# A change to a kernel

A Trainium2 kernel in raw Bass. Each change is traced through the code before it is run; then its result is given, and at the end why.

## The inputs

From the reference program:

~~~python
kernel_name = 'mk_decoder_preln_d2_seqx_r4_0ae1ba'
~~~

The reference program's inputs, by name, type and shape:

~~~text
x: float32 [2, 1024, 256]
ctx_1024: float32 [2, 77, 256]
mask_BxS2_bf0: bool [2, 77]
L0_attn_norm_w: float32 [256]
L0_attn_W_in: float32 [1024, 256]
L0_attn_conv_w: float32 [512, 1, 4]
L0_attn_conv_b: float32 [512]
L0_attn_W_x: float32 [192, 512]
L0_attn_W_dt: float32 [512, 64]
L0_attn_b_dt: float32 [512]
L0_attn_A_log: float32 [512, 64]
L0_attn_Dp: float32 [512]
L0_attn_W_out: float32 [256, 512]
L0_xattn_W_q: float32 [256, 256]
L0_xattn_W_k: float32 [256, 256]
L0_xattn_W_v: float32 [256, 256]
L0_xattn_W_o: float32 [256, 256]
L0_ffn_ln1_w: float32 [256]
L0_ffn_ln1_b: float32 [256]
L0_ffn_ln2_w: float32 [256]
L0_ffn_ln2_b: float32 [256]
L0_ffn_conv_w: float32 [256, 1, 3]
L0_ffn_attn_w: float32 [256, 768]
L0_ffn_proj_w: float32 [256, 256]
L0_ffn_router_w: float32 [256, 4]
L0_ffn_expert_wv: float32 [4, 256, 2048]
L0_ffn_expert_proj: float32 [4, 1024, 256]
L1_attn_w_qkv: float32 [768, 256]
L1_attn_w_proj: float32 [256, 256]
L1_attn_b_proj: float32 [256]
L1_xattn_W: float32 [256, 256]
L1_xattn_b: float32 [256]
L1_ffn_W1: float32 [1024, 256]
L1_ffn_b1: float32 [1024]
L1_ffn_W2: float32 [256, 1024]
L1_ffn_b2: float32 [256]
~~~

## The kernel

This version passes the check below. Parts that the changes do not touch are left out, as marked.

~~~python
from contextlib import ExitStack
import concourse.bass as bass
from concourse import mybir
F32 = mybir.dt.float32
BF16 = mybir.dt.bfloat16
I32 = mybir.dt.int32
ALU = mybir.AluOpType
ACT = mybir.ActivationFunctionType
AX = mybir.AxisListType
P = 128
B, T, D = 2, 1024, 256
N = B * T
C = D // P
W = 512
NCH = N // W
CPB = T // W
DI, DS, DC, DR = 512, 64, 4, 64
CI = DI // P
PAIR = 2
DB = P // PAIR
G, NB = DS // PAIR, DI // DB
QT = W // P
H, DK = 16, 16
S2 = 77
E_, FF = 4, 1024
TAPS = 3
EPS = 1e-5
# ... lines 28 to 33 left out
class Signal:
    def __init__(self, sem):
        self.sem, self.base = sem, 0
    def at(self, k):
        return self.base + k
    def passed(self, k):
        self.base += k
class Core:
    def __init__(self, nc, ctx):
        self.nc, self.ctx, self.signals, self.names = nc, ctx, {}, 0
    def sb(self, name, shape, dt=F32, ctx=None):
        self.names += 1
        return (ctx or self.ctx).enter_context(self.nc.sbuf_tensor(f"{name}_{self.names}", shape, dt))
    def sig(self, name):
        if name not in self.signals:
            self.signals[name] = Signal(self.ctx.enter_context(self.nc.semaphore(name)))
        return self.signals[name]
def spread(ap, k):
    p, n = ap.shape
    return ap.rearrange("p (a n) -> p a n", a=1).broadcast_to([p, k, n])
def load(k, pairs):
    moved = k.sig("moved")
    with k.nc.Block() as block:
        @block.sync
        def _(sp):
            for dst, src in pairs:
# ... lines 60 to 71 stand in the diff
        r0 = k.sb("norm_r0", [P, NCH, W], ctx=ctx)
        r0sq = k.sb("norm_r0sq", [P, NCH, W], ctx=ctx)
        rstd = k.sb("norm_rstd", [P, NCH, W], ctx=ctx)
        first = k.sb("norm_first", [P, 1], ctx=ctx)
        block = ctx.enter_context(nc.Block())
        body = dst if centre else src
        VAR = NCH
        BY_POOL = NCH // 2
        def chunk(t, c):
            return t[:, :, c * W:(c + 1) * W]
        if loads:
            moved = k.sig("moved")
            @block.sync
            def _(sp):
                for to, source in loads:
                    sp.dma_start(to, source).then_inc(moved.sem, 16)
                for to, source in later:
                    sp.dma_start(to, source).then_inc(later_in.sem, 16)
                sp.wait_ge(moved.sem, moved.at(16 * len(loads)))
        @block.tensor
        def _(pe):
            def means(c):
                for b in range(C):
                    mm = pe.matmul(ps[:, c, :], k.inv[:, :], src[:, b, c * W:(c + 1) * W],
                                   start=(b == 0), stop=(b == C - 1))
                mm.then_inc(mean_ready.sem, 1)
            def variances(c):
                pe.wait_ge(squared.sem, squared.at(c + 1))
                for b in range(C):
                    mm = pe.matmul(ps[:, VAR + c, :], k.inv[:, :], sq[:, c, b, :], start=(b == 0), stop=(b == C - 1))
                mm.then_inc(var_ready.sem, 1)
            for c in range(NCH + 1):
                if centre and c < NCH:
# ... lines 105 to 110 stand in the diff
                dve.wait_ge(mean_ready.sem, mean_ready.at(c + 1))
                dve.tensor_tensor(chunk(dst, c), chunk(src, c), spread(ps[:, c, :], C),
                                  ALU.subtract).then_inc(centred.sem, 1)
            def invert(c):
                dve.wait_ge(var_ready.sem, var_ready.at(c + 1))
                dve.wait_ge(root_squared.sem, root_squared.at(c + 1))
                dve.scalar_tensor_tensor(rstd[:, c, :], ps[:, VAR + c, :], float(eps), r0sq[:, c, :],
                                         ALU.add, ALU.mult).then_inc(newton.sem, 1)
                dve.wait_ge(newton.sem, newton.at(c + 1))
                dve.wait_ge(halved.sem, halved.at(c + 1))
                dve.scalar_tensor_tensor(rstd[:, c, :], rstd[:, c, :], 3.0, r0[:, c, :], ALU.subtract, ALU.mult)\
                   .then_inc(rstd_ready.sem, 1)
            def scale(c):
                dve.wait_ge(rstd_ready.sem, rstd_ready.at(c + 1))
                dve.tensor_tensor(chunk(dst, c), chunk(body, c), spread(rstd[:, c, :], C),
                                  ALU.mult).then_inc(scaled_dve.sem, 1)
            for c in range(NCH + 2):
                if centre and c < NCH:
                    centre_chunk(c)
                if c >= 2:
# ... lines 131 to 136 stand in the diff
                if centre:
                    act.wait_ge(centred.sem, centred.at(c + 1))
                act.activation(sq[:, c, :, :], chunk(body, c), ACT.Square).then_inc(squared.sem, 1)
            def root(c):
                act.wait_ge(var_ready.sem, var_ready.at(c + 1))
                act.activation(r0[:, c, :], ps[:, VAR + c, :], ACT.Abs_reciprocal_sqrt,
                               bias=k.eps[:, 0:1] if eps == EPS else k.eps[:, 1:2]).then_inc(root_ready.sem, 1)
# ... lines 144 to 147 left out
            def affine_chunk(c):
                if c < BY_POOL:
                    act.wait_ge(scaled.sem, scaled.at(c + 1))
                else:
                    act.wait_ge(scaled_dve.sem, scaled_dve.at(c - BY_POOL + 1))
                for b in range(C):
                    x = dst[:, b, c * W:(c + 1) * W]
                    act.activation(x, x, ACT.Identity, scale=weight[:, b:b + 1],
                                   bias=bias[:, b:b + 1] if bias is not None else 0.0).then_inc(normed.sem, 1)
            act.activation(first[:], k.eps[:, 0:1], ACT.Abs_reciprocal_sqrt).then_inc(root_ready.sem, 1)
            for c in range(NCH + 1):
                if c < NCH:
                    square(c)
                if c:
                    root(c - 1)
# ... lines 163 to 168 stand in the diff
                pool.memset(to, value).then_inc(filled.sem, 1)
                pool.wait_ge(filled.sem, filled.at(n + 1))
            for c in range(BY_POOL):
                pool.wait_ge(rstd_ready.sem, rstd_ready.at(c + 1))
                if not centre:
                    pool.wait_ge(squared.sem, squared.at(c + 1))
                pool.tensor_tensor(chunk(dst, c), chunk(body, c), spread(rstd[:, c, :], C),
                                   ALU.mult).then_inc(scaled.sem, 1)
            pool.wait_ge(scaled.sem, scaled.at(BY_POOL))
        ctx.pop_all().close()
    if centre:
        mean_ready.passed(NCH)
        centred.passed(NCH)
    for s in (squared, var_ready, root_squared, newton, halved, rstd_ready):
        s.passed(NCH)
    root_ready.passed(NCH + 1)
    scaled.passed(BY_POOL)
    scaled_dve.passed(NCH - BY_POOL)
    if affine:
        normed.passed(NCH * C)
# ... lines 189 to 198 stand in the diff
        self.attended, self.pairs, self.fetches = attended, pairs, fetches
def project(k, tiles, banks=8, pending=None, beside=()):
    nc, ps = k.nc, k.ps
    own = len(tiles)
    if pending:
        tiles = tiles + pending.tiles
    summed = k.sig("summed")
    taken = {"act": k.sig("taken_act"), "dve": k.sig("taken_dve")}
    followed, went_by = k.sig("followed"), k.sig("went_by")
    done = {"act": 0, "dve": 0}
    count = []
    for t in tiles:
        done[t.engine] += 1
        count.append(done[t.engine])
    with nc.Block() as block:
        @block.tensor
        def _(pe):
            for n, t in enumerate(tiles):
                if n >= banks:
                    old = tiles[n - banks]
                    pe.wait_ge(taken[old.engine].sem, taken[old.engine].at(count[n - banks]))
                if n >= own:
                    pe.wait_ge(pending.attended.sem, pending.attended.at(2 * pending.needs[n - own]))
                for i, (lhs, rhs) in enumerate(t.products):
                    mm = pe.matmul(ps[0:t.rows, n % banks, 0:t.cols], lhs, rhs, start=(i == 0),
                                   stop=(i == len(t.products) - 1))
                mm.then_inc(summed.sem, 1)
        def take_all(eng, name):
            for n, t in enumerate(tiles):
                if pending and name == "dve" and n == min(own, banks):
                    pending.normalise(eng)
                if t.engine == name:
                    eng.wait_ge(summed.sem, summed.at(n + 1))
                    t.take(eng, ps[0:t.rows, n % banks, 0:t.cols]).then_inc(taken[name].sem, 1)
                    if t.then:
                        eng.wait_ge(taken[name].sem, taken[name].at(count[n]))
                        t.then(eng).then_inc(followed.sem, 1)
        @block.scalar
        def _(act):
            take_all(act, "act")
        @block.vector
        def _(dve):
            for n, step in enumerate(beside):
                if n:
                    dve.wait_ge(went_by.sem, went_by.at(n))
                step(dve).then_inc(went_by.sem, 1)
            take_all(dve, "dve")
        if pending:
            @block.sync
            def _(sp):
                pending.fetch(sp)
    summed.passed(len(tiles))
    went_by.passed(len(beside))
    followed.passed(sum(1 for t in tiles if t.then))
    for name in taken:
        taken[name].passed(done[name])
# ... lines 255 to 259 left out
def copy_to(dst, func=ACT.Copy, scale=1.0):
    return lambda eng, bank: eng.activation(dst, bank, func, scale=scale)
def dve_copy_to(dst):
    return lambda eng, bank: eng.tensor_copy(dst, bank)
def steps(k, name, ops):
    chain = k.sig(name)
    with k.nc.Block() as block:
        def run(eng, mine):
            for n, (who, call) in enumerate(ops):
                if who == mine:
                    if n:
                        eng.wait_ge(chain.sem, chain.at(n))
                    call(eng).then_inc(chain.sem, 1)
            eng.wait_ge(chain.sem, chain.at(len(ops)))
        @block.vector
        def _(dve):
            run(dve, "dve")
        @block.scalar
        def _(act):
            run(act, "act")
        @block.gpsimd
        def _(pool):
            run(pool, "pool")
    chain.passed(len(ops))
# ... lines 284 to 298 left out
def mamba(k, a):
    X = k.X
    with ExitStack() as ctx:
        room = [k.sb(n, [P, QT, NB, PAIR, DB], ctx=ctx) for n in ("dbu_even", "dbu_odd")]
        flat = [r[:, :, :, :, :].rearrange("p a b c d -> p (a b c d)") for r in room]
        XN = flat[0].rearrange("p (c n) -> p c n", c=C)
# ... lines 305 to 310 left out
        norm(k, X, XN, loads=weights + [(w_out[:], a["w_out"]), (vec[:], a["mamba_vec"]), (A[:], a["a_log"]),
                                        (rms_w[:], a["rms_w"])])
        add_into(k, X, XN)
        norm(k, XN, XN, centre=False, eps=EPS_F32, weight=rms_w)
# ... lines 315 to 319 left out
    at = [sum(sizes[:n]) for n in range(4)]
# ... lines 321 to 324 left out
def mamba_batch(k, b, a, room, flat, w, w_out, vec, A, diag, ctx):
    X = k.X
# ... lines 327 to 342 left out
    tiles = []
    for h in range(CPB):
        for m in range(C):
            prods = [(w_out[:, c, m * P:(m + 1) * P], zs[:, c, h * W:(h + 1) * W]) for c in range(CI)]
# ... lines 347 to 349 left out
def scan_inputs(k, b, flat, xn, w, vec, A, diag, zs, du_t, b_t, near, first_dbu, ctx):
    nc, ps = k.nc, k.ps
# ... lines 352 to 361 left out
    summed, taken, taken_dve = k.sig("summed"), k.sig("taken_act"), k.sig("taken_dve")
# ... lines 363 to 377 left out
        return tile[0] == "C" or tile[0] == "du" and tile[1] == 1
# ... lines 379 to 381 left out
    def bank(tile):
        return ps[:, index[tile] % 8, :]
    def softplus(dve, h):
        cols = slice(h * W, (h + 1) * W)
        x, e = delta[:, :, cols], e_[:, h]
        n = h * SOFT
        for f, (_, b) in enumerate(LOG1P_PAIRS):
# ... lines 389 to 391 left out
            dve.scalar_tensor_tensor(poly[:], square[:, (h * PAIRS + f) % ROOM], b, poly[:] if f else e,
                                     ALU.add, ALU.mult).then_inc(soft.sem, 1)
        dve.wait_ge(soft.sem, soft.at(n + PAIRS))
        dve.scalar_tensor_tensor(poly[:], e, LOG1P_REAL, poly[:], ALU.add, ALU.mult).then_inc(soft.sem, 1)
        dve.wait_ge(soft.sem, soft.at(n + PAIRS + 1))
        dve.wait_ge(taken.sem, taken.at(take_no["delta", h, CI - 1]))
        dve.scalar_tensor_tensor(x, poly[:], LOG1P_LEAD, x, ALU.mult, ALU.add).then_inc(soft.sem, 1)
        dve.wait_ge(soft.sem, soft.at(n + PAIRS + 2))
        dve.wait_ge(u_stored.sem, u_stored.at(16 * (h + 1)))
        dve.tensor_tensor(u[:, :, cols], x, u[:, :, cols], ALU.mult).then_inc(soft.sem, 1)
    with nc.Block() as block:
        @block.tensor
        def _(pe):
            if b:
                pe.wait_ge(again.sem, again.at(16 * 4))
            for n, (kind, h, m) in enumerate(order):
                if n >= 8:
                    old = order[n - 8]
                    sem = taken_dve if by_dve(old) else taken
                    pe.wait_ge(sem.sem, sem.at(take_no[old]))
# ... lines 412 to 417 left out
                elif kind == "delta":
                    if m == 0:
                        pe.wait_ge(taken.sem, taken.at(take_no["low", h, 0]))
# ... lines 421 to 430 left out
                else:
                    o, rows = (DR + DS, DS) if kind == "C" else (0, P)
# ... lines 433 to 437 left out
                mm.then_inc(summed.sem, 1)
        @block.scalar
        def _(act):
            def take(kind, h, m, dst, func, source=None, **kw):
                tile = (kind, h, m)
                act.wait_ge(summed.sem, summed.at(index[tile] + 1))
                act.activation(dst, bank(tile) if source is None else source, func, **kw).then_inc(taken.sem, 1)
# ... lines 445 to 455 left out
            def magnitude_of(h):
                for m in range(CI):
                    act.wait_ge(summed.sem, summed.at(index["delta", h, m] + 1))
# ... lines 459 to 463 left out
            def silu_u(h):
                for m in range(CI):
                    act.wait_ge(convolved.sem, convolved.at(h * CI + m + 1))
                    x = u[:, m, h * W:(h + 1) * W]
                    act.activation(x, x, ACT.Silu, bias=vec[:, m, DC:DC + 1]).then_inc(u_ready.sem, 1)
# ... lines 469 to 480 left out
            def first_products():
# ... lines 482 to 485 left out
                for t in range(QT):
                    act.wait_ge(taken.sem, taken.at(take_no["du", 0, t]))
# ... lines 488 to 513 left out
        def _(dve):
            def convolve(h):
                for m in range(CI):
                    x = u[:, m, h * W:(h + 1) * W]
                    dve.wait_ge(taken.sem, taken.at(take_no["xm", h, m]))
# ... lines 519 to 525 left out
            def take(tile, dst, rows=P):
                dve.wait_ge(summed.sem, summed.at(index[tile] + 1))
                dve.tensor_copy(dst, bank(tile)[0:rows, :]).then_inc(taken_dve.sem, 1)
# ... lines 529 to 538 left out
        def _(pool):
            if b == 0:
# ... lines 541 to 544 left out
                pool.tensor_scalar(A[:], A[:], -1.0, None, ALU.mult).then_inc(prepared.sem, 1)
# ... lines 546 to 559 left out
                sp.wait_ge(taken_dve.sem, taken_dve.at(take_no["C", h, 0]))
# ... lines 561 to 601 left out
def spread_delta(k, sp, b, h, to, here):
    rows = k.d_rows[b].rearrange("(b d) t -> d b t", d=DB)
    for n in range(PAIR):
        sp.dma_start(to[n * DB:(n + 1) * DB, :, :], rows[:, :, h * W:(h + 1) * W]).then_inc(here.sem, 16)
def scan(k, b, A, room, du_t, b_t, near, diag, zs, reload, ctx):
    nc, ps = k.nc, k.ps
# ... lines 608 to 621 left out
    weighed, summed, carried = k.sig("weighed"), k.sig("states_summed"), k.sig("carried")
# ... lines 623 to 626 left out
    def count(signal, q, i, per, n):
        return i * per + signal.at(q * LOOPS * per + n)
    def at(i, n):
        return slice(i + n, i + n + 1) if isinstance(i, int) else bass.ds(i + n, 1)
# ... lines 631 to 636 left out
    def product(q, i, g, n, t):
# ... lines 638 to 641 left out
        chunk = q * QT + t
        return (room[(g + 1) % 2][:, t, :, n, :], du_t[:, chunk, :].rearrange("p (b d) -> p b d", d=DB),
                b_t[:, chunk, at(i * (GB * PAIR), (g + 1) * PAIR + n)])
    with nc.Block() as block:
# ... lines 646 to 734 left out
        def _(pe):
# ... lines 736 to 754 left out
            def sums(q, i, quad):
# ... lines 756 to 760 left out
                mm.then_inc(summed.sem, 1)
# ... lines 762 to 787 left out
class Job:
    def __init__(self, q, kk, v, out):
        self.q, self.kk, self.v, self.out = q, kk, v, out
def attention(k, jobs, nk, causal, recip, lag, wo, ctx):
    nc, ps = k.nc, k.ps
# ... lines 793 to 796 left out
    for job in jobs:
        job.qx = k.sb("qx", [P, 2, C, T], ctx=ctx)
        job.kx = k.sb("kx", [P, 2, C, nk], ctx=ctx)
        job.vh = k.sb("vh", [P, GROUPS, 4, KT, 2 * DK], ctx=ctx)
# ... lines 801 to 809 left out
    def fetch_sums(queue, here, pair):
        e, qc, c = places[pair]
        cols = slice(qc * W, (qc + 1) * W)
        parts = k.o_rows[e, c, :, :, cols].rearrange("(j w) r t -> w j r t", w=2)
        queue.dma_start(jobs[e].q[:, c, cols], parts[0]).then_inc(here.sem, 16)
        queue.dma_start(recip[:, pair % SLOTS, :], parts[1]).then_inc(here.sem, 16)
    def normalise(dve, pair):
# ... lines 817 to 825 left out
        dve.tensor_tensor(x, x, inverse, ALU.mult).then_inc(attended.sem, 1)
    steps_of, ends = [], []
    for job in jobs:
# ... lines 829 to 837 left out
    with ExitStack() as c2:
# ... lines 839 to 841 left out
        def _(pe):
            def scores(s):
                job, qc, group, t, first, _, _ = steps_of[s]
# ... lines 845 to 848 left out
                for j in range(4):
                    m = 2 * s + j // 2
                    rows = slice(32 * j, 32 * j + 32)
# ... lines 852 to 860 left out
            def sums(s):
                job, qc, group, t, first, opens, closes = steps_of[s]
# ... lines 863 to 923 left out
    tiles, needs = [], []
    for e, job in enumerate(jobs):
        for h in range(CPB):
            for m in range(C):
                prods = [(wo[:, c, m * P:(m + 1) * P], job.q[:, c, h * W:(h + 1) * W]) for c in range(C)]
# ... lines 929 to 933 left out
def maxima(k, jobs, nk, causal, prob, ctx):
    nc, ps = k.nc, k.ps
# ... lines 936 to 942 left out
    NJ = len(jobs)
    fills = []
# ... lines 945 to 954 left out
    with ExitStack() as c2:
        negmax = k.sb("negmax", [P, NJ, TILES, H], ctx=c2)
        far = k.sb("negmax_far", [P, NJ, TILES, H], ctx=c2)
        rows = k.sb("max_rows", [H, NJ, T], ctx=c2)
        block = c2.enter_context(nc.Block())
        @block.scalar
        def _(act):
            for job in jobs:
                act.activation(job.qx[:, 0], job.q, ACT.Copy, scale=k.heads[:, 0:1]).then_inc(masked_act.sem, 1)
                act.activation(job.kx[:, 0], job.kk, ACT.Identity, scale=k.heads[:, 2:3],
                               bias=k.heads[:, 4:5]).then_inc(masked_act.sem, 1)
        @block.gpsimd
        def _(pool):
            pool.wait_ge(masked_act.sem, masked_act.at(2 * NJ))
            pool.wait_ge(masked_dve.sem, masked_dve.at(2 * NJ))
            for e, job in enumerate(jobs):
                pool.memset(job.vh[:], 1.0).then_inc(v_spread.sem, 1)
# ... lines 972 to 1009 left out
        def _(dve):
            for job in jobs:
                dve.tensor_scalar(job.qx[:, 1], job.q, k.heads[:, 1:2], None, ALU.mult).then_inc(masked_dve.sem, 1)
# ... lines 1013 to 1027 left out
            dve.tensor_copy(rows[:].rearrange("p e t -> p (e t)"),
                            ps[0:H, 0:NJ * CPB, :].rearrange("p a b -> p (a b)")).then_inc(copied.sem, 1)
        @block.sync
        def _(sp):
            sp.wait_ge(copied.sem, copied.at(1))
            for e, job in enumerate(jobs):
                for group in range(H // 4):
                    c, par = divmod(group, 2)
                    first = 16 * (1 - par)
                    sp.dma_start(job.qx[first:P:32, par, c, :], rows[4 * group:4 * group + 4, e, :])\
# ... lines 1038 to 1046 left out
    turned.passed(1)
    copied.passed(1)
    max_in.passed(16 * NJ * H // 4)
def add_bank(x):
    return lambda eng, bank: eng.tensor_tensor(x, x, bank, ALU.add)
def cross(k, a):
    X = k.X
    with ExitStack() as ctx:
# ... lines 1055 to 1061 stand in the diff
            kk = k.sb("kk", [P, C, S2], ctx=ctx)
            v = k.sb("v", [P, 1, D], ctx=ctx)
# ... lines 1064 to 1079 stand in the diff
    X = k.X
    with ExitStack() as ctx:
        H2 = k.sb("H2", [P, C, N], ctx=ctx)
        vec = k.sb("ffn_vec", [P, C, 4 + TAPS], ctx=ctx)
        with ExitStack() as c1:
            norm(k, X, H2, loads=[(vec[:], a["ffn_vec"])])
            HN = k.sb("HN", [P, C, N], ctx=c1)
            w = k.sb("w_attn", [P, C, 5 * D], ctx=c1)
            wo = k.sb("w_proj", [P, C, D], ctx=c1)
            rope = k.sb("rope", [P, 2, T], ctx=c1)
            norm(k, H2, HN, weight=vec[:, :, 0], bias=vec[:, :, 1],
                 loads=[(w[:], a["ffn_attn"]), (wo[:], a["ffn_proj"]), (rope[:], a["rope"])])
            qs = [k.sb("q", [P, C, T], ctx=c1) for b in range(B)]
            recip = k.sb("recip", [P, 2, W], ctx=c1)
            pending = None
            for b in range(B):
                with ExitStack() as c2:
                    pending = causal_batch(k, b, HN, H2, vec, w, wo, rope, qs[b], recip, pending, c2)
            project(k, [], pending=pending)
        experts(k, a, H2, vec)
def causal_batch(k, b, HN, H2, vec, w, wo, rope, q, recip, pending, ctx):
    kk = k.sb("kk", [P, C, T], ctx=ctx)
    v = k.sb("v", [P, T // P, D], ctx=ctx)
    with ExitStack() as c2:
# ... lines 1104 to 1106 left out
        for c in range(C):
            x = HN[:, c, b * T:(b + 1) * T]
            ops.append(("dve", lambda e, c=c, x=x: e.tensor_scalar(hc[:, c, :], x, vec[:, c, 6:7], None, ALU.mult)))
# ... lines 1110 to 1112 left out
        steps(k, "chain", ops)
        tiles = []
        for h in range(CPB):
            cols = slice(h * W, (h + 1) * W)
            for n, (dst, table, into) in enumerate(((q, 0, None), (turned[:, 0], 1, q), (kk, 0, None),
                                                    (turned[:, 1], 1, kk))):
                for m in range(C):
                    prods = [(w[:, c, n * D + m * P:n * D + (m + 1) * P], hc[:, c, cols]) for c in range(C)]
                    x, y = dst[:, m, cols], into[:, m, cols] if into else None
                    tiles.append(Tile(prods, "dve", lambda e, bank, x=x, table=table, cols=cols:
                                      e.tensor_tensor(x, bank, rope[:, table, cols], ALU.mult),
                                      then=(lambda e, x=x, y=y: e.tensor_tensor(y, y, x, ALU.add)) if into else None))
            for t in range(4 * h, 4 * h + 4):
                prods = [(hc[:, c, t * P:(t + 1) * P], w[:, c, 4 * D:5 * D]) for c in range(C)]
                tiles.append(Tile(prods, "act", copy_to(v[:, t, :]), cols=D))
        project(k, tiles, pending=pending)
    return attention(k, [Job(q[:], kk[:], v, H2[:, :, b * T:(b + 1) * T])], T, True, recip, 3, wo, ctx)
def experts(k, a, H2, vec):
    nc, ps, X = k.nc, k.ps, k.X
    FT = FF // P
    TT = N // P
    NT = TT + E_ - 1
    with ExitStack() as ctx:
# ... lines 1136 to 1138 left out
        rows = k.sb("rows", [P, TT, D], ctx=ctx)
        wr = k.sb("w_router", [P, C, E_], ctx=ctx)
        before = k.sb("before", [P, P], ctx=ctx)
# ... lines 1142 to 1146 left out
        norm(k, H2, HN, weight=vec[:, :, 2], bias=vec[:, :, 3],
             loads=[(wr[:], a["router"]), (before[:], a["before"]), (counts[:], a["tile_counts"]),
                    (xs, k.zeros[:].rearrange("p (a d) -> p a d", a=1).broadcast_to([P, NT, D]))],
             later=[(wv[:], a["expert_wv"]), (wp[:], a["expert_proj"])], later_in=weights_in)
# ... lines 1151 to 1182 left out
def sort_tokens(k, X, H2, HN, wr, before, counts, rows, slot, expert):
    nc, ps = k.nc, k.ps
    TT = N // P
    NT = TT + E_ - 1
    with ExitStack() as ctx:
# ... lines 1188 to 1190 left out
        ones = k.sb("ones", [P, P], ctx=ctx)
# ... lines 1192 to 1205 left out
        with nc.Block() as block:
            @block.tensor
            def _(pe):
# ... lines 1209 to 1226 left out
                pe.matmul(ps[:, 1, TT * E_:2 * TT * E_], ones[:], flat, start=True, stop=True).then_inc(counted.sem, 1)
# ... lines 1228 to 1234 left out
            def _(pool):
                pool.tensor_tensor(X[:], X[:], H2[:], ALU.add).then_inc(added.sem, 1)
                pool.wait_ge(added.sem, added.at(1))
            @block.vector
            def _(dve):
# ... lines 1240 to 1247 left out
                dve.memset(ones[:], 1.0).then_inc(sorting.sem, 1)
# ... lines 1249 to 1285 left out
class Beat:
    def __init__(self, i, c):
        self.i, self.c = i, c
    def times(self, per, extra=0):
        return per * self.c + extra if self.i is None else self.i * (2 * per) + (per * self.c + extra)
    def wait(self, eng, signal, per, extra):
        if self.i is not None or per * self.c + extra > 0:
            eng.wait_ge(signal.sem, self.times(per, signal.base + extra))
    def next(self, n=1):
        return Beat(self.i, self.c + n)
def run_tiles(k, wv, wp, rows, slot, expert, weights_in, NT, ctx):
    nc, ps = k.nc, k.ps
    FT = FF // P
# ... lines 1299 to 1324 left out
    with nc.Block() as block:
        @block.gpsimd
        def _(pool):
            for t in range(N // P):
                pool.indirect_dma_start(k.xs, bass.IndirectOffsetOnAxis(ap=slot[:, t:t + 1], axis=0),
                                        rows[:, t, :], None).then_inc(scattered.sem, 16)
        @block.sync
        def _(sp):
# ... lines 1333 to 1340 left out
            sp.wait_ge(scattered.sem, scattered.at(16 * (N // P)))
# ... lines 1342 to 1434 left out
        def _(dve):
            def body(tile, p):
                for h in range(2):
                    tile.wait(dve, gated, 2, h + 1)
                    tile.wait(dve, hid_turned, 2, h - 1)
                    dve.tensor_tensor(hid[:, h, :], gate[:, h, :], ps[:, 2 * h + 1, :], ALU.mult)\
# ... lines 1441 to 1443 left out
                    dve.tensor_scalar(hid_t[:, h, :, :], ps[:, HID + h, :].rearrange("p (f n) -> p f n", f=HT),
                                      1.0, None, ALU.mult).then_inc(hid_copied.sem, 1)
            all_tiles(dve, body)
    scattered.passed(16 * (N // P))
# ... lines 1448 to 1452 left out
    for s in (pair, gated, hidden, hid_turned, hid_copied, down):
        s.passed(2 * NT)
def linear(k, a):
    nc, ps, X = k.nc, k.ps, k.X
    with ExitStack() as ctx:
        XN = k.sb("XN", [P, C, N], ctx=ctx)
        w = k.sb("w_qkv", [P, C, 3 * D], ctx=ctx)
# ... lines 1460 to 1488 stand in the diff
                tok = range(b * T // P, (b + 1) * T // P)
                kc = slice(c * P, (c + 1) * P)
                for dst, right in ((ctxw, [vt[:, t, kc] for t in tok]), (ksw, [ones[:] for t in tok])):
                    tiles.append(Tile([(kt[:, t, kc], r) for t, r in zip(tok, right)], "dve",
                                      lambda e, bank, dst=dst, b=b, c=c: e.tensor_tensor(dst[:, b, c, :], bank, same[:],
                                                                                         ALU.mult), cols=P))
        project(k, tiles)
# ... lines 1496 to 1498 left out
        summed, root, root_sq = k.sig("lin_summed"), k.sig("lin_root"), k.sig("lin_root_sq")
        newton, attended = k.sig("lin_newton"), k.sig("lin_attended")
# ... lines 1501 to 1503 left out
        with nc.Block() as block:
            @block.tensor
            def _(pe):
                def products(n):
                    h, c = divmod(n, C)
                    cols = slice(h * W, (h + 1) * W)
                    if n >= 2:
                        pe.wait_ge(attended.sem, attended.at(n - 1))
                    pe.matmul(ps[:, Z + n % 2, :], ksw[:, h // CPB, c, :], q[:, c, cols], start=True, stop=True)
                    pe.matmul(ps[:, SUM + n % 2, :], ctxw[:, h // CPB, c, :], q[:, c, cols], start=True, stop=True)\
                      .then_inc(summed.sem, 1)
# ... lines 1515 to 1529 left out
            def _(act):
                for n in range(NT):
                    act.wait_ge(summed.sem, summed.at(n + 1))
                    if n >= 2:
                        act.wait_ge(attended.sem, attended.at(n - 1))
                    act.activation(r0[:, n % 2, :], ps[:, Z + n % 2, :], ACT.Abs_reciprocal_sqrt,
                                   bias=k.eps[:, 1:2]).then_inc(root.sem, 1)
# ... lines 1537 to 1539 left out
            def _(dve):
                def attend(n):
# ... lines 1542 to 1544 left out
                    dve.scalar_tensor_tensor(x, ps[:, Z + n % 2, :], EPS_F32, r, ALU.add, ALU.mult).then_inc(newton.sem, 1)
                    dve.wait_ge(newton.sem, newton.at(2 * n + 1))
                    dve.scalar_tensor_tensor(x, x, 2.0, r, ALU.subtract, ALU.mult).then_inc(newton.sem, 1)
                    dve.wait_ge(newton.sem, newton.at(2 * n + 2))
                    dve.scalar_tensor_tensor(o[:, c, h * W:(h + 1) * W], x, -1.0, ps[:, SUM + n % 2, :],
                                             ALU.mult, ALU.mult).then_inc(attended.sem, 1)
                def add(h):
                    for m in range(C):
                        x = X[:, m, h * W:(h + 1) * W]
                        dve.wait_ge(projected.sem, projected.at(h * C + m + 1))
                        dve.scalar_tensor_tensor(x, ps[:, OUT + (h % 2) * C + m, :], bias[:, m:m + 1], x,
# ... lines 1556 to 1561 left out
        for s in (summed, root, root_sq, attended, projected, added):
            s.passed(NT)
        newton.passed(2 * NT)
def cross_one(k, a):
    nc, ps, X = k.nc, k.ps, k.X
    G = W // P
    with ExitStack() as ctx:
        XN = k.sb("XN", [P, C, N], ctx=ctx)
        w = k.sb("w_one", [P, C, D], ctx=ctx)
        bias = k.sb("one_bias", [P, C], ctx=ctx)
        cx = k.sb("cx", [P, C, B * S2], ctx=ctx)
        ct = k.sb("ct", [P, B, D], ctx=ctx)
# ... lines 1574 to 1595 stand in the diff
        tiles = []
        for h in range(NCH):
            b = h // CPB
            for g in range(G):
                t = h * G + g
# ... lines 1601 to 1607 stand in the diff
        steps(k, "chain", [("dve", lambda e: e.tensor_reduce(tflat, flat, AX.X, ALU.max)),
                           ("dve", lambda e: e.tensor_tensor(flat, flat, tb, ALU.subtract)),
                           ("act", lambda e: e.activation(flat, flat, ACT.Exp)),
                           ("dve", lambda e: e.tensor_reduce(tflat, flat, AX.X, ALU.add)),
                           ("dve", lambda e: e.reciprocal(tflat, tflat)),
                           ("dve", lambda e: e.tensor_tensor(flat, flat, tb, ALU.mult)),
                           ("dve", lambda e: e.memset(pt[:], 0.0))])
        turned, copied = k.sig("turned"), k.sig("pt_copied")
        with nc.Block() as block:
            @block.tensor
            def _(pe):
                for h in range(NCH):
                    for g in range(G):
                        mm = pe.transpose(ps[0:S2, h, g * P:(g + 1) * P], sc[:, h, g, :], k.ident[:])
                    mm.then_inc(turned.sem, 1)
            @block.scalar
            def _(act):
                for h in range(NCH):
                    act.wait_ge(turned.sem, turned.at(h + 1))
                    act.activation(pt[0:S2, h, :], ps[0:S2, h, :], ACT.Copy).then_inc(copied.sem, 1)
        turned.passed(NCH)
        copied.passed(NCH)
        tiles = []
        for h in range(NCH):
            for m in range(C):
                tiles.append(Tile([(ct[:, h // CPB, m * P:(m + 1) * P], pt[:, h, :])], "dve",
                                  add_bank(X[:, m, h * W:(h + 1) * W])))
        project(k, tiles)
# ... lines 1636 to 1642 left out
def feed_forward(k, a):
    X = k.X
    FT = FF // P
    with ExitStack() as ctx:
        XN = k.sb("XN", [P, C, N], ctx=ctx)
# ... lines 1648 to 1651 left out
        norm(k, X, XN, loads=[(w1[:], a["ff_w1"]), (w2[:], a["ff_w2"]), (b1[:], a["ff_b1"]), (b2[:], a["ff_b2"])])
# ... lines 1653 to 1655 left out
        steps(k, "chain", [("dve", lambda e: e.tensor_reduce(s[:, 0:1], w1[:], AX.X, ALU.add, apply_absolute_value=True)),
                           ("dve", lambda e: e.tensor_reduce(s[:, 1:2], w2[:], AX.X, ALU.add, apply_absolute_value=True))])
        project(k, [Tile([(k.inv[:], s[:])], "dve", lambda e, bank: e.tensor_scalar(
            r[:], bank, D / (D * FF), 1e-8, ALU.mult, ALU.max), cols=2)])
        steps(k, "chain", [("dve", lambda e: e.reciprocal(r[:], r[:]))]
              + [("dve", step) for step in ternary_steps(w1[:], r[:, 0:1], room[:])])
        hid = k.sb("ff_hid", [P, FT, N], ctx=ctx)
        tiles = []
        for h in range(NCH):
            cols = slice(h * W, (h + 1) * W)
            for f in range(FT):
                prods = [(w1[:, c * FF + f * P:c * FF + (f + 1) * P], XN[:, c, cols]) for c in range(C)]
                tiles.append(Tile(prods, "act", lambda e, bank, f=f, cols=cols: e.activation(
                    hid[:, f, cols], bank, ACT.Gelu, bias=b1[:, f:f + 1])))
        project(k, tiles, beside=ternary_steps(w2[:], r[:, 1:2], room[:]))
        tiles = []
        for h in range(NCH):
            cols = slice(h * W, (h + 1) * W)
            for m in range(C):
                prods = [(w2[:, f * D + m * P:f * D + (m + 1) * P], hid[:, f, cols]) for f in range(FT)]
# ... lines 1676 to 1679 left out
def build(nc, a, out, stages=None):
    ctx = ExitStack()
    with ctx:
        k = Core(nc, ctx)
        k.ps = ctx.enter_context(nc.psum_tensor("ps", [P, 8, W], F32))
        k.X = k.sb("X", [P, C, N])
# ... lines 1686 to 1688 left out
        k.eps = k.sb("eps", [P, 2])
        k.roots = k.sb("roots", [P, len(LOG1P_PAIRS)])
        k.c_rows = nc.dram_tensor("c_rows", (B, DS, T), F32).ap()
        k.d_rows = nc.dram_tensor("d_rows", (B, DI, T), F32).ap()
# ... lines 1693 to 1705 left out
            steps(k, "chain", [
                ("dve", lambda e: e.memset(k.inv[:], 1.0 / D)),
                ("dve", lambda e: e.memset(k.zeros[:], 0.0)),
                ("dve", lambda e: e.memset(k.eps[:, 0:1], EPS)),
                ("dve", lambda e: e.memset(k.eps[:, 1:2], EPS_F32)),
            ] + [
# ... lines 1712 to 1806 left out
~~~

## The check

Each version is built for the chip and then run in the instruction-level simulator with its race detector on. The run must end, and the outputs must be finite and agree with the reference within bounds. A version can fail by a data race, a semaphore race, a deadlock, NaN or inf, wrong values, a read of memory that it has not written, or a refusal by the build. The simulator fills memory that was never written with NaN and refuses most reads of bytes that still belong to an earlier tile.

## Change 1, to the kernel above

~~~diff
--- before.py
+++ after.py
@@ -60,12 +60,14 @@
                 sp.dma_start(dst, src).then_inc(moved.sem, 16)
             sp.wait_ge(moved.sem, moved.at(16 * len(pairs)))
     moved.passed(16 * len(pairs))
-def norm(k, src, dst, centre=True, eps=EPS, weight=None, bias=None, loads=(), later=(), later_in=None, fills=()):
+def norm(k, src, dst, centre=True, eps=EPS, weight=None, bias=None, loads=(), later=(), later_in=None, fills=(),
+         tiles=()):
     nc, ps = k.nc, k.ps
     mean_ready, centred, squared = k.sig("mean_ready"), k.sig("centred"), k.sig("squared")
     var_ready, root_ready, root_squared = k.sig("var_ready"), k.sig("root_ready"), k.sig("root_squared")
     newton, halved, rstd_ready = k.sig("newton"), k.sig("halved"), k.sig("rstd_ready")
     scaled, scaled_dve, normed, filled = k.sig("scaled"), k.sig("scaled_dve"), k.sig("normed"), k.sig("filled")
+    summed, taken, done, count = k.sig("summed"), signals_taken(k), *takes_of(tiles)
     affine = weight is not None
     with ExitStack() as ctx:
         sq = k.sb("norm_sq", [P, NCH, C, W], ctx=ctx)
@@ -105,6 +107,25 @@
                     means(c)
                 if c:
                     variances(c - 1)
+            if tiles:
+                pe.wait_ge(moved.sem, moved.at(16 * len(loads)))
+            for n, t in enumerate(tiles):
+                if n < NCH:
+                    if centre:
+                        pe.wait_ge(centred.sem, centred.at(n + 1))
+                elif n < 2 * NCH:
+                    pe.wait_ge(newton.sem, newton.at(n - NCH + 1))
+                else:
+                    old = n - 2 * NCH
+                    pe.wait_ge(taken[tiles[old].engine].sem, taken[tiles[old].engine].at(count[old]))
+                if t.chunk is not None:
+                    if affine:
+                        pe.wait_ge(normed.sem, normed.at((t.chunk + 1) * C))
+                    elif t.chunk < BY_POOL:
+                        pe.wait_ge(scaled.sem, scaled.at(t.chunk + 1))
+                    else:
+                        pe.wait_ge(scaled_dve.sem, scaled_dve.at(t.chunk - BY_POOL + 1))
+                multiply(pe, ps, t, n % 8).then_inc(summed.sem, 1)
         @block.vector
         def _(dve):
             def centre_chunk(c):
@@ -131,6 +152,7 @@
                     invert(c - 2)
                     if c - 2 >= BY_POOL:
                         scale(c - 2)
+            take_tiles(dve, "dve", k, tiles, count)
         @block.scalar
         def _(act):
             def square(c):
@@ -163,6 +185,7 @@
             if affine:
                 for c in range(NCH):
                     affine_chunk(c)
+            take_tiles(act, "act", k, tiles, count)
         @block.gpsimd
         def _(pool):
             for n, (to, value) in enumerate(fills):
@@ -189,10 +212,32 @@
     if loads:
         moved.passed(16 * len(loads))
     filled.passed(len(fills))
+    summed.passed(len(tiles))
+    for name in taken:
+        taken[name].passed(done[name])
 class Tile:
-    def __init__(self, products, engine, take, rows=P, cols=W, then=None):
+    def __init__(self, products, engine, take, rows=P, cols=W, then=None, chunk=None):
         self.products, self.engine, self.take, self.rows, self.cols = products, engine, take, rows, cols
-        self.then = then
+        self.then, self.chunk = then, chunk
+def signals_taken(k):
+    return {"act": k.sig("taken_act"), "dve": k.sig("taken_dve")}
+def takes_of(tiles):
+    done = {"act": 0, "dve": 0}
+    count = []
+    for t in tiles:
+        done[t.engine] += 1
+        count.append(done[t.engine])
+    return done, count
+def multiply(pe, ps, t, bank):
+    for i, (lhs, rhs) in enumerate(t.products):
+        mm = pe.matmul(ps[0:t.rows, bank, 0:t.cols], lhs, rhs, start=(i == 0), stop=(i == len(t.products) - 1))
+    return mm
+def take_tiles(eng, name, k, tiles, count):
+    summed, taken = k.sig("summed"), k.sig("taken_" + name)
+    for n, t in enumerate(tiles):
+        if t.engine == name:
+            eng.wait_ge(summed.sem, summed.at(n + 1))
+            t.take(eng, k.ps[0:t.rows, n % 8, 0:t.cols]).then_inc(taken.sem, 1)
 class Pending:
     def __init__(self, fetch, normalise, tiles, needs, attended, pairs, fetches):
         self.fetch, self.normalise, self.tiles, self.needs = fetch, normalise, tiles, needs
@@ -1055,7 +1100,6 @@
         XN = k.sb("XN", [P, C, N], ctx=ctx)
         w = [k.sb(n, [P, C, D], ctx=ctx) for n in ("wq", "wk", "wv", "wo")]
         cx = k.sb("cx", [P, C, B * S2], ctx=ctx)
-        norm(k, X, XN, loads=[(cx[:], a["ctx"])] + [(t[:], a["cross_" + n]) for t, n in zip(w, "qkvo")])
         recip = k.sb("recip", [P, B * CPB * C, W], ctx=ctx)
         jobs, tiles = [], []
         for b in range(B):
@@ -1064,16 +1108,18 @@
             jobs.append(Job(k.sb("q", [P, C, T], ctx=ctx)[:], kk[:], v, X[:, :, b * T:(b + 1) * T]))
         steps(k, "chain", [("dve", lambda e, job=job: e.memset(job.v[:], 0.0)) for job in jobs])
         for b, job in enumerate(jobs):
+            for h in range(CPB):
+                for m in range(C):
+                    prods = [(w[0][:, c, m * P:(m + 1) * P], XN[:, c, b * T + h * W:b * T + (h + 1) * W])
+                             for c in range(C)]
+                    tiles.append(Tile(prods, "act", copy_to(job.q[:, m, h * W:(h + 1) * W]), chunk=b * CPB + h))
+        for b, job in enumerate(jobs):
             for m in range(C):
-                cols = slice(m * P, (m + 1) * P)
-                for h in range(CPB):
-                    prods = [(w[0][:, c, cols], XN[:, c, b * T + h * W:b * T + (h + 1) * W]) for c in range(C)]
-                    tiles.append(Tile(prods, "act", copy_to(job.q[:, m, h * W:(h + 1) * W])))
-                prods = [(w[1][:, c, cols], cx[:, c, b * S2:(b + 1) * S2]) for c in range(C)]
+                prods = [(w[1][:, c, m * P:(m + 1) * P], cx[:, c, b * S2:(b + 1) * S2]) for c in range(C)]
                 tiles.append(Tile(prods, "dve", dve_copy_to(job.kk[:, m, :]), cols=S2))
             prods = [(cx[:, c, b * S2:(b + 1) * S2], w[2][:, c, :]) for c in range(C)]
             tiles.append(Tile(prods, "dve", dve_copy_to(job.v[0:S2, 0, :]), rows=S2, cols=D))
-        project(k, tiles)
+        norm(k, X, XN, loads=[(cx[:], a["ctx"])] + [(t[:], a["cross_" + n]) for t, n in zip(w, "qkvo")], tiles=tiles)
         pending = attention(k, jobs, S2, False, recip, 9, w[3], ctx)
         project(k, [], pending=pending)
 def decoder(k, a):
@@ -1460,29 +1506,27 @@
         wo = k.sb("w_lproj", [P, C, D], ctx=ctx)
         bias = k.sb("lbias", [P, C], ctx=ctx)
         same = k.sb("same_head", [P, P], ctx=ctx)
-        norm(k, X, XN, loads=[(w[:], a["lin_qkv"]), (wo[:], a["lin_proj"]), (bias[:], a["lin_bias"]),
-                              (same[:], a["same_head"])])
         q = k.sb("lq", [P, C, N], ctx=ctx)
         o = k.sb("lo", [P, C, N], ctx=ctx)
         kt = k.sb("lk", [P, N // P, D + 1], ctx=ctx)
         vt = k.sb("lv", [P, N // P, D], ctx=ctx)
+        ones = k.sb("lones", [P, P], ctx=ctx)
+        steps(k, "chain", [("dve", lambda e: e.memset(ones[:], 1.0))])
         tiles = []
-        for t in range(N // P):
-            prods = [(XN[:, c, t * P:(t + 1) * P], w[:, c, D:3 * D]) for c in range(C)]
-            tiles.append(Tile(prods, "act", lambda e, bank, t=t: e.activation(kt[:, t, 0:D], bank[:, 0:D], ACT.Relu)))
-            tiles.append(Tile([(XN[:, c, t * P:(t + 1) * P], w[:, c, 2 * D:3 * D]) for c in range(C)], "dve",
-                              dve_copy_to(vt[:, t, :]), cols=D))
-            tiles[-2].cols = D
-            tiles[-2].products = [(l, r[:, 0:D]) for l, r in prods]
         for h in range(NCH):
+            for t in range(h * W // P, (h + 1) * W // P):
+                x = [XN[:, c, t * P:(t + 1) * P] for c in range(C)]
+                tiles.append(Tile([(x[c], w[:, c, D:2 * D]) for c in range(C)], "act",
+                                  copy_to(kt[:, t, 0:D], ACT.Relu), cols=D, chunk=h))
+                tiles.append(Tile([(x[c], w[:, c, 2 * D:3 * D]) for c in range(C)], "dve",
+                                  dve_copy_to(vt[:, t, :]), cols=D, chunk=h))
             for m in range(C):
                 prods = [(w[:, c, m * P:(m + 1) * P], XN[:, c, h * W:(h + 1) * W]) for c in range(C)]
-                tiles.append(Tile(prods, "act", copy_to(q[:, m, h * W:(h + 1) * W], ACT.Relu)))
-        project(k, tiles)
+                tiles.append(Tile(prods, "act", copy_to(q[:, m, h * W:(h + 1) * W], ACT.Relu), chunk=h))
+        norm(k, X, XN, loads=[(w[:], a["lin_qkv"]), (wo[:], a["lin_proj"]), (bias[:], a["lin_bias"]),
+                              (same[:], a["same_head"])], tiles=tiles)
         ctxw = k.sb("ctxw", [P, B, C, P], ctx=ctx)
         ksw = k.sb("ksw", [P, B, C, P], ctx=ctx)
-        ones = k.sb("lones", [P, P], ctx=ctx)
-        steps(k, "chain", [("dve", lambda e: e.memset(ones[:], 1.0))])
         tiles = []
         for b in range(B):
             for c in range(C):
@@ -1574,22 +1618,20 @@
         mask_in = k.sb("mask_in", [P, B, S2], I32, ctx=ctx)
         mask = k.sb("mask", [P, B, S2], ctx=ctx)
         steps(k, "chain", [("dve", lambda e: e.memset(ct[:], 0.0))])
+        yp = k.sb("yp", [P, C, B * S2], ctx=ctx)
+        xp = k.sb("xp", [P, C, N], ctx=ctx)
+        relu = lambda dst, m: (lambda e, bank: e.activation(dst, bank, ACT.Relu, bias=bias[:, m:m + 1]))
+        tiles = []
+        for h in range(NCH):
+            for m in range(C):
+                prods = [(w[:, c, m * P:(m + 1) * P], XN[:, c, h * W:(h + 1) * W]) for c in range(C)]
+                tiles.append(Tile(prods, "act", relu(xp[:, m, h * W:(h + 1) * W], m), chunk=h))
+        for m in range(C):
+            tiles.append(Tile([(w[:, c, m * P:(m + 1) * P], cx[:, c, :]) for c in range(C)], "act",
+                              relu(yp[:, m, :], m), cols=B * S2))
         norm(k, X, XN, loads=[(w[:], a["one_w"]), (bias[:], a["one_bias"]), (cx[:], a["ctx"]),
                               (ct[0:S2, :, :], a["ctx_rows"])]
-             + [(mask_in[:, b, :], a["mask"][b:b + 1, :].broadcast_to([P, S2])) for b in range(B)])
-        yp = k.sb("yp", [P, C, B * S2], ctx=ctx)
-        xp = k.sb("xp", [P, C, N], ctx=ctx)
-        steps(k, "chain", [("dve", lambda e: e.tensor_copy(mask[:], mask_in[:])),
-                           ("dve", lambda e: e.tensor_scalar(mask[:], mask[:], -3e38, 10.0, ALU.mult, ALU.mult))])
-        tiles = []
-        for m in range(C):
-            relu = lambda dst, m: (lambda e, bank: e.activation(dst, bank, ACT.Relu, bias=bias[:, m:m + 1]))
-            tiles.append(Tile([(w[:, c, m * P:(m + 1) * P], cx[:, c, :]) for c in range(C)], "act",
-                              relu(yp[:, m, :], m), cols=B * S2))
-            for h in range(NCH):
-                prods = [(w[:, c, m * P:(m + 1) * P], XN[:, c, h * W:(h + 1) * W]) for c in range(C)]
-                tiles.append(Tile(prods, "act", relu(xp[:, m, h * W:(h + 1) * W], m)))
-        project(k, tiles)
+             + [(mask_in[:, b, :], a["mask"][b:b + 1, :].broadcast_to([P, S2])) for b in range(B)], tiles=tiles)
         sc = k.sb("sc", [P, NCH, G, S2], ctx=ctx)
         top = k.sb("top", [P, NCH, G], ctx=ctx)
         pt = k.sb("pt", [P, NCH, W], ctx=ctx)
@@ -1601,7 +1643,8 @@
                 prods = [(xp[:, c, t * P:(t + 1) * P], yp[:, c, b * S2:(b + 1) * S2]) for c in range(C)]
                 tiles.append(Tile(prods, "dve", lambda e, bank, b=b, h=h, g=g: e.tensor_tensor(
                     sc[:, h, g, :], bank, mask[:, b, :], ALU.add), cols=S2))
-        project(k, tiles)
+        project(k, tiles, beside=[lambda e: e.tensor_copy(mask[:], mask_in[:]),
+                                  lambda e: e.tensor_scalar(mask[:], mask[:], -3e38, 10.0, ALU.mult, ALU.mult)])
         flat = sc[:].rearrange("p h g s -> p (h g) s")
         tflat = top[:].rearrange("p h g -> p (h g)")
         tb = top[:].rearrange("p h (g a) -> p (h g) a", a=1).broadcast_to([P, NCH * G, S2])
~~~

### Trace

1. The hunks, in order.
   - `norm` header: new `tiles`, plus `summed`, `taken`, `done`, `count`.
   - `norm` PE stream: projection tiles after the statistics, banks `n % 8`; waits on `moved`, `centred`, `newton`, `taken_*`, `normed`/`scaled`/`scaled_dve`; increments `summed`.
   - `norm` DVE and ACT streams: `take_tiles` appended.
   - `norm` tail: `summed`, `taken` bases advanced. `Tile.chunk` and the helpers `signals_taken`, `takes_of`, `multiply`, `take_tiles` added.
   - `cross`: q tiles first with chunks, then kk and v; `norm` runs them all, after the `job.v` memset.
   - `linear`: tiles regrouped by h, `ones` allocated and set earlier, tiles run in `norm`.
   - `cross_one`: xp tiles then yp tiles in `norm`; the two `mask` operations leave `steps`.
   - `cross_one` score projection: the two `mask` operations become `beside`.

2. Banks on first use. NCH is 4, so means occupy banks 0 to 3 and variances banks 4 to 7. Can tile 0 overwrite mean bank 0 while DVE reads it? Tile n below 4 waits `centred.at(n + 1)`, incremented by the DVE subtract that reads `ps[:, c, :]`. Tile 0 waits for 1, tile 3 for 4. Each bank is released by its only printed reader.

3. Tiles 4 to 7 take banks 4 to 7. Two readers exist: ACT `root` and the first DVE op of `invert`. Tile 4 waits `newton.at(1)`, incremented by that DVE op, which itself waits `root_squared.at(1)`. The producer of `root_squared` is in lines left out; its name and the r0sq operand place it after `root`. `newton` receives one increment per chunk in the printed `invert`, agreeing with `passed(NCH)`. Tile 7 waits for 4. The printed lines support the release, subject to that omitted producer.

4. Reuse from tile 8. In `linear` each h gives 4*2 + 2 = 10 tiles, 40 in all. Tile 8 (q, ACT) uses bank 0 and waits for tile 0's ACT take, count 1. Tile 9 waits for tile 1's DVE take, count 1. A middle one, tile 20 (h=2, t=8, kt), waits on tile 12; tile 12 is ACT, and the ACT tiles before it are 0, 2, 4, 6, 8, 9 and 10, so its count is 8. Tile 39 waits on tile 31. Each take increments its own engine's signal in tile order, so the counts match `takes_of`.

5. Does this make a cycle? PE issues all means and variances before any tile. ACT and DVE finish the norm work before `take_tiles`, and that work needs only the statistics, not tiles. Tile 39 waits on taken 31, whose `summed` 32 was issued earlier on PE. Pool needs `rstd_ready` only. No edge leads back.

6. XN reads. A tile with chunk 0 or 1 waits `scaled.at(1)` or `at(2)`; chunks 2 and 3 wait `scaled_dve.at(1)` or `at(2)`. BY_POOL is 2. Both scaling instructions cover all C halves in `chunk(dst, c)`. In `cross`, the chunks over n = 0..7 are 0,0,1,1,2,2,3,3, equal to b*2+h, and the columns b*1024+h*512 are the same chunk. In `linear`, t runs 4h to 4h+3, columns within chunk h. In `cross_one`, the xp columns are chunk h. The reads are covered.

7. Weights and loaded operands. PE waits `moved.at(16 * len(loads))` before tile 0: 80 in `cross`, 64 in `linear`, 96 in `cross_one`. The full count means the data landed, as the Trainium skill says on DMA. `moved` is bound because every tile caller passes loads. ACT's `bias` read in `cross_one` follows `summed`, incremented after that PE wait. Tiles without a chunk (kk, v, yp) need only this. `later` is empty here. Closed.

8. Counter bases. `summed.passed(len(tiles))` and `taken[name].passed(done[name])` match 14 tiles in `cross` (8 ACT, 6 DVE), 40 in `linear` (24 ACT, 16 DVE) and 10 in `cross_one` (10 ACT). These agree with the increments of `multiply` and `take_tiles`. With empty `tiles`, nothing moves.

9. Space. Norm scratch is 16 + 8 + 8 + 8 = 40 KiB. In `linear` it now coexists with X 16, XN 16, q 16, o 16, kt about 16, vt 16 and about 9 of weights, near 145 KiB plus small constants. That is far below about 208 KiB. The allocations nest.

10. Initial values. `job.v` is set to zero in a `steps` block that ends with all ops awaited, then rows 0 to 76 are overwritten by the DVE take. `ones` in `linear` is awaited the same way and read only by a later project. `ct` is set before its DMA, as the `steps` call still precedes `norm`. The take of kt writes columns 0:D, and the printed matmul reads `kt[:, t, kc]` inside that range. Closed.

11. The `mask` move. Before, a `steps` chain ended with `eng.wait_ge(chain.sem, chain.at(len(ops)))`, so both writes were complete before the score tiles. Now `project` runs on DVE:
    `if n: dve.wait_ge(went_by.sem, went_by.at(n))` then `step(dve).then_inc(went_by.sem, 1)`.
    For n=0: `tensor_copy(mask, mask_in)`, went_by becomes 1. For n=1: wait 1, the in-place `tensor_scalar`, went_by becomes 2. The loop ends. `mask_in` was loaded under `moved`, so the first read is sound. What awaits 2?

12. The next DVE line is `take_all(dve, "dve")`. `pending` is None, so tile 0 does `eng.wait_ge(summed.sem, summed.at(1))`, then `tensor_tensor(sc[:, 0, 0, :], bank, mask[:, 0, :], ALU.add)`. `summed` comes from PE, which reads xp and yp into bank 0 and never waits on `went_by`. Tile 0 has n < banks, so PE has no DVE wait at all. Does anything else order the `tensor_scalar` write of `mask` before this read? `went_by.at(2)` is waited on nowhere; `passed(len(beside))` only moves the base.

13. Could DVE queue order suffice? The Trainium skill, VectorE page, says the DRAIN between operations does not make a same-engine read-after-write safe, and that a tail read just after its write was measured stale without a semaphore. The read of `mask[:, 0, :]` is the instruction directly after the write, with only an unrelated wait between them. The other `beside` use, in `feed_forward`, has tiles that are all ACT and do not read w2, so it never needed the final wait. Here the DVE take does read the result.

14. Rest of the score projection: 16 tiles over 8 banks; tile 8 waits `taken_dve` 1. This is sound for banks. From tile 8 on, the first take is complete, but that does not protect the first take itself. Tile 0's read of `mask` remains unordered on every schedule.

15. Weighing. The merged projections hold in banks, counts, reads and space. The fault is the missing wait between the second `beside` step, which writes `mask`, and the first DVE take, which reads it. The edge is absent whatever the timing, so a race detector is expected to report a read-after-write race on `mask` in `cross_one`, ahead of any value comparison. Wrong values would be second.

Verdict before the run: it fails with a data race (chance of passing: 5 in 100).

### Result

The version failed with a data race.

~~~text
RaceCondition: Single-core race (core 0)
READ(mask_192) without proper synchronization with prior op WRITE(mask_192) which is DVE instruction #1696, but this READ is only synchronized with DVE instructions through #1695.
Prior Instruction I-17976 : DVE TensorScalarPtr wait:S[went_by]>=1 out=[dt.float32@mask_192_set:[[154, 128], [1, 154]]] in=[dt.float32@mask_192_set:[[154, 128], [1, 154]], -300000000000000000000000000000000000000, 10] op0=AluOpType.mult reverse0=False op1=AluOpType.mult reverse1=False apply_transpose=False is_tensor_scalar_addr=False is_scalar_tensor_tensor=False is_tensor_tensor_scan=False negate_second_output=False  update:S[went_by]++1
Current Instruction I-17978 : DVE TensorTensor wait:S[summed]>=221 out=[dt.float32@sc_200_set:[[1232, 128], [1, 77]]] in=[dt.float32@ps_set:[[4096, 128], [1, 77]], dt.float32@mask_192_set:[[154, 128], [1, 77]]] op=AluOpType.add  update:S[taken_dve]++1
~~~

## Trying a fix

Steps 11 to 13 found this. The prior operation, I-17976, is the second `beside` step, DVE #1696; the current one, I-17978, is the first score take, synchronized only through #1695. Its `summed` wait (221) covers PE alone. `project` must await `went_by.at(len(beside))`, covering every caller.

~~~diff
--- before.py
+++ after.py
@@ -288,4 +288,6 @@
                     dve.wait_ge(went_by.sem, went_by.at(n))
                 step(dve).then_inc(went_by.sem, 1)
+            if beside:
+                dve.wait_ge(went_by.sem, went_by.at(len(beside)))
             take_all(dve, "dve")
         if pending:
~~~

The new wait follows the last `beside` step and precedes every DVE take, so all reads of `mask` come after both writes. Two steps give two increments, and the base moves only after the block, so the count is reachable and no other engine is involved. `feed_forward` gains the same harmless wait. No memory is added. The remaining risk is a later fault hidden by this one, in code left out or in the value comparison; the trace found none. Chance of passing: 92 in 100.

The patched version passed the check.

The pass confirms that waiting for the last `beside` step removes the reported race and that no second fault hid behind it in the simulator; the patched version was not run on a chip. The patch cures the fault and keeps the whole change. The added wait holds back no take that could have gone earlier in `cross_one`, and the printed tiles of `feed_forward` that run with `beside` are all on ACT.

## Why change 1 failed

The deciding rule rests on what step 13 takes from the Trainium skill's VectorE page: the DRAIN between operations does not make a same-engine read-after-write safe, so the pair needs a wait or an explicit drain between. That page measured stale `[P,1]` operands and stale tails. This take reads the first 77 of 154 written columns, a case those measurements do not settle, so harm on a chip is unclear. Before the change, the closing wait on `chain` in `steps` protected both mask operations.

The trace in hindsight. The forecast before the run was right, and steps 11 to 13 decided it.

Step 5 says "Pool needs `rstd_ready` only". Pool also waits for `filled` per fill, for `squared` when `centre` is false, and for `scaled` at its end. The tile callers use the default centring and pass no fills, and the last wait is on Pool's own increments, so no cycle follows.

Step 3 rested on a left-out line for the producer of `root_squared`. The patched version leaves those `norm` lines alone, so its pass settles the doubts about merged banks, counts and space for the simulator.

To carry over. When work moves from a helper that ends by waiting for its last operation into one that only chains each step to the one before, check that a wait for the last step or an explicit drain precedes the first reader in the same block, even on the same VectorE queue.
